# A change to a kernel

A Trainium2 kernel in raw Bass. Each change is traced through the code before it is run; then its result is given, and at the end why.

## The inputs

From the reference program:

~~~python
kernel_name = 'mk_gps_d1_gnn_r16_56a22f'
~~~

The reference program's inputs, by name, type and shape:

~~~text
x: float32 [3125, 256]
src: int32 [103125]
dst: int32 [103125]
edge_attr_5: float32 [103125, 5]
node_type_19: int32 [3125]
L0_gnn_Wk: float32 [19, 256, 192]
L0_gnn_bk: float32 [19, 192]
L0_gnn_Wq: float32 [19, 256, 192]
L0_gnn_bq: float32 [19, 192]
L0_gnn_Wv: float32 [19, 256, 192]
L0_gnn_bv: float32 [19, 192]
L0_gnn_Wa: float32 [19, 512, 256]
L0_gnn_ba: float32 [19, 256]
L0_gnn_gamma: float32 [19, 256]
L0_gnn_beta: float32 [19, 256]
L0_gnn_w_time: float32 [32]
L0_gnn_b_time: float32 [32]
L0_mix_wq: float32 [256, 256]
L0_mix_bq: float32 [256]
L0_mix_wk: float32 [256, 256]
L0_mix_bk: float32 [256]
L0_mix_wv: float32 [256, 256]
L0_mix_bv: float32 [256]
L0_mix_wo: float32 [256, 256]
L0_mix_bo: float32 [256]
L0_ffn_gate_w: float32 [256, 16]
L0_ffn_gate_b: float32 [16]
L0_ffn_w1: float32 [16, 256, 512]
L0_ffn_b1: float32 [16, 512]
L0_ffn_w2: float32 [16, 512, 256]
L0_ffn_b2: float32 [16, 256]
L0_ffn_gamma: float32 [256]
L0_ffn_beta: float32 [256]
~~~

## The kernel

This version passes the check below. Parts that the changes do not touch are left out, as marked.

~~~python
from contextlib import ExitStack, contextmanager
import numpy as np
import concourse.bass as bass
from concourse import mybir
F32 = mybir.dt.float32
BF16 = mybir.dt.bfloat16
I32 = mybir.dt.int32
U8 = mybir.dt.uint8
ALU = mybir.AluOpType
ACT = mybir.ActivationFunctionType
AX = mybir.AxisListType
P = 128
N = 3125
D = 256
NB = (N + P - 1) // P
NP = NB * P
# ... lines 17 to 26 left out
HI = NP // LO + 1
# ... lines 28 to 33 left out
TYPES = 19
# ... lines 35 to 40 left out
QKV = 2 * PROJ + DK
# ... lines 42 to 49 left out
EXPERTS = 16
FF = 512
FC = FF // P
# ... lines 53 to 55 left out
TT = (NP + TYPES * (P - 1)) // P
# ... lines 57 to 59 left out
class Chain:
    def __init__(self, eng, sem):
        self.eng, self.sem, self.n, self.term = eng, sem, 0, 0
# ... lines 63 to 66 left out
    def post(self, ins):
        ins.then_inc(self.sem, 1)
        self.n += 1
        return self.n
# ... lines 71 to 83 left out
        self.eng, self.sem, self.step = eng, sem, step
# ... lines 85 to 98 left out
def bc(ap, axis, count):
    shape = list(ap.shape)
    shape.insert(axis, count)
    return ap.unsqueeze(axis).broadcast_to(shape)
def wait(eng, sem, value):
    if not isinstance(value, int) or value > 0:
        eng.wait_ge(sem, value)
# ... lines 106 to 122 left out
def places(nc, link, hot, total, run, fresh, within, tiles, own, past, numbers, place, tile_k, tile_ki):
    kinds, groups = total.shape[1], total.shape[2]
# ... lines 125 to 156 left out
AHEAD = 3
# ... lines 158 to 161 left out
def prepare(nc, a, dr, kp, sem):
    consts, ident, identb, iota, xn = kp["consts"], kp["ident"], kp["identb"], kp["iota"], kp["xn"]
    iota_b, pidx = kp["iota_b"], kp["pidx"]
    wbig = kp["wbig"]
    rloc, isl, fn_i, node2, spot = kp["rloc"], kp["isl"], kp["fn_i"], kp["node2"], kp["spot"]
    tplace, tile_t, tile_ti = kp["tplace"], kp["tile_t"], kp["tile_ti"]
    lo_d, rec_d, msg_d, kvq_d, typed_d, typed_out_d, mix_d, flg_d, f2_d, part_d, bias_d = (
        dr[n] for n in ("lo", "rec", "msg", "kvq", "typed", "typed_out", "mix", "flg", "f2", "part", "bias"))
    with ExitStack() as ctx:
        def sb(name, shape, dt=F32):
            return ctx.enter_context(nc.sbuf_tensor(name, shape, dt))
# ... lines 173 to 218 left out
        same = [ring([DIRS, GB, P], BF16) for _ in range(2)]
# ... lines 220 to 229 left out
        before = sb("before", [P, P])
# ... lines 231 to 256 left out
        brow = [xt([QKV]) for _ in range(AHEAD)]
        row = [xt([D]) for _ in range(AHEAD)]
        rowT = xt([2, P])
# ... lines 260 to 304 left out
        psM = psK + psE
        psH = [psO[0], psO[1]]
        s_iota = sem("s_iota")
        s_clear = sem("s_clear")
# ... lines 309 to 422 left out
        def _(sp):
# ... lines 424 to 428 left out
            sp.wait_ge(s_clear, 1)
# ... lines 430 to 437 left out
            for n, w in enumerate(("w_time", "b_time")):
                sp.dma_start(wrow[:, n, :], a["L0_gnn_" + w].rearrange("(o n) -> o n", o=1)).then_inc(s_wrow, 16)
# ... lines 440 to 450 left out
            sp.dma_start(typed_d.rearrange("(p n) c -> p n c", p=P), bc(zero[:, 0:D], 1, TT)).then_inc(s_zero, 16)
# ... lines 452 to 458 left out
            def low_load(g):
                wait(sp, s_olt, g - 1)
                for d in range(DIRS):
                    sp.dma_start(lorow[g % 2][half(d), :, :].rearrange("p b e -> p (b e)"),
                                 lo_d[d, g * GB * P:(g + 1) * GB * P].rearrange("(o n) -> o n", o=1).broadcast_to([LO, GB * P])).then_inc(s_low[g % 2], 16)
            def tile_load(n):
# ... lines 465 to 468 left out
                kind = sp.value_load(tile_ti[0:1, n:n + 1], min_val=0, max_val=TYPES - 1)
# ... lines 470 to 474 left out
                sp.dma_start(brow[u], bias_d[bass.ds(kind, 1), :].broadcast_to([P, QKV])).then_inc(s_wt[u], 16)
# ... lines 476 to 480 left out
            for g in range(ROUNDS):
                if g + 2 < GROUPS:
                    low_load(g + 2)
                if g == LN_AT - 2:
                    sp.wait_ge(s_logs, 3)
                    sp.wait_ge(s_clear, 2)
# ... lines 487 to 507 left out
            for to, w in ((mkv[:, :, 0, :], "wk"), (mkv[:, :, 1, :], "wv"), (mq, "wq"), (mo_w, "wo")):
                sp.dma_start(to, a["L0_mix_" + w].rearrange("(c p) o -> p c o", p=P)).then_inc(s_mw, 16)
            sp.dma_start(mb[:, 0:2], a["L0_mix_bq"].rearrange("(c p) -> p c", p=P), allow_slow_non_contiguous=True).then_inc(s_mw, 16)
            for n, w in enumerate(("bk", "bv", "bo")):
                sp.dma_start(mbr[:, n, :], a["L0_mix_" + w].rearrange("(o d) -> o d", o=1).broadcast_to([P, D])).then_inc(s_mw, 16)
# ... lines 513 to 525 left out
        def _(pool):
# ... lines 527 to 534 left out
            def back_rows(b):
                u = b % BACKS
                wait(pool, s_bout[u], 16 * (b // BACKS))
                pool.indirect_dma_start(out=back[:, u, :], out_offset=None, in_=typed_out_d,
                                        in_offset=bass.IndirectOffsetOnAxis(ap=tplace[:, b:b + 1], axis=0)).then_inc(s_back[u], 16)
            for g in range(GROUPS):
                if g == TYPED_AT:
                    pool.wait_ge(s_place, 1)
                    pool.wait_ge(s_zero, 16 * 4)
                    for b in range(NB):
                        pool.indirect_dma_start(out=typed_d, out_offset=bass.IndirectOffsetOnAxis(ap=tplace[:, b:b + 1], axis=0),
                                                in_=xn[:, b, :], in_offset=None).then_inc(s_typed, 16)
                pool.wait_ge(s_pos, g + 1)
                wait(pool, s_scat[g % 3], 16 * GB * (g // 3))
                for t in range(g * GB, g * GB + GB):
                    pool.indirect_dma_start(out=rec_d, out_offset=bass.IndirectOffsetOnAxis(ap=pos1[:, t:t + 1], axis=0),
                                            in_=stage[:, t, :], in_offset=None).then_inc(s_scat[g % 3], 16)
            for u in range(2):
                pool.wait_ge(s_tout[u], 16 * (TT // 2))
# ... lines 554 to 559 left out
        def _(act):
# ... lines 561 to 601 left out
            def turn_rows(n):
                act.wait_ge(s_turned, n + 1)
                wait(act, s_tmm, n)
                nc.scalar.copy(rowT[:, :, :].rearrange("p c n -> p (c n)"), psT0[:, 0:D]).then_inc(s_rowT, 1)
# ... lines 606 to 680 left out
        def _(dve):
            link = Chain(dve, s_dve)
            nc.vector.memset(typ_i[:, :], 0)
            nc.vector.memset(attr[:, KEYS - 1, :], 0.0).then_inc(s_clear, 1)
# ... lines 685 to 692 left out
            nc.vector.tensor_scalar(identb[:, :], iota[:, 0:P], pidx[:, :], None, ALU.is_equal).then_inc(s_const, 1)
# ... lines 694 to 698 left out
            nc.vector.tensor_scalar(ident[:, :], iota[:, 0:P], pidx[:, :], None, ALU.is_equal).then_inc(s_const, 1)
# ... lines 700 to 743 left out
            nc.vector.scalar_tensor_tensor(stage_i[:, :, 4], hiT[:, :, 1], float(LO), loT[:, :, 1], ALU.mult, ALU.add).then_inc(s_other, 1)
# ... lines 745 to 757 left out
            def low_hot(g):
                dve.wait_ge(s_low[g % 2], 32 * (g // 2 + 1))
                wait(dve, s_rank, 2 * (g - 2))
                nc.vector.tensor_scalar(olt[g % 3][:, :, :], lorow[g % 2][:, :, :], p64[:, :], None, ALU.is_equal).then_inc(s_olt, 1)
# ... lines 762 to 771 left out
            def low_part(g):
# ... lines 773 to 775 left out
                nc.vector.tensor_tensor(ilo[u][:, :, :], by_batch(past_it[u]), ihi[u][:, :, :], ALU.subtract).then_inc(s_ilo, 1)
# ... lines 777 to 801 left out
            def tile_out(n):
# ... lines 803 to 806 left out
                nc.vector.tensor_tensor(kvrow[u][:, PROJ + TD:KVQ], psK0[:, PROJ:QKV], brow[n % AHEAD][:, PROJ:QKV], ALU.add).then_inc(s_kvrow, 1)
# ... lines 808 to 811 left out
            for g in range(ROUNDS):
# ... lines 813 to 828 left out
                if g == LN_AT - 3:
                    dve.wait_ge(s_logs, 3)
                    dve.wait_ge(s_lod, 64)
                    nc.vector.memset(xn[:, NB - 1, :], 0.0).then_inc(s_clear, 1)
# ... lines 833 to 836 left out
                if g == TYPE_AT:
# ... lines 838 to 843 left out
                    nc.vector.tensor_tensor(hot_t, bc(typ[:, :], 2, TYPES), bc(iota[:, 0:TYPES], 1, NB), ALU.is_equal).then_inc(s_hot, 1)
# ... lines 845 to 859 left out
            for h in range(NH):
# ... lines 861 to 864 left out
                nc.vector.tensor_scalar(fot[h % 2][:, T1:T1 + T2], iota_b[:, 0:T2], where[:, 3, h:h + 1], None, ALU.is_equal).then_inc(s_fo, 1)
# ... lines 866 to 902 left out
            to, end, slot = ftmp[:, 0, :], ftmp[:, 1, :], ftmp2[:, 0, :]
# ... lines 904 to 981 left out
            for t in range(-1, QT):
# ... lines 983 to 986 left out
                if t >= 0:
                    for b in range(4 * t, 4 * t + queried(t) // P):
                        dve.wait_ge(s_ops, b + 1)
                        wait(dve, s_mout[b % 4], 16 * (b // 4))
                        nc.vector.tensor_tensor(mo[b % 4], psM[b % 4][:, 0:D], mbr[:, 2, :], ALU.add).then_inc(s_mo, 1)
        @block.tensor
        def _(pe):
# ... lines 994 to 1041 left out
            def rank(g, j):
# ... lines 1043 to 1051 left out
                to = [psO[2 * d + c][:, at:at + HI] for d in range(DIRS)]
# ... lines 1053 to 1076 left out
            for g in range(ROUNDS):
# ... lines 1078 to 1088 left out
                if g == TYPE_AT:
# ... lines 1090 to 1092 left out
                    nc.tensor.matmul(psT0[:, 0:NB * TYPES], ones[:, :], hot_flat, start=True, stop=True).then_inc(s_pst, 1)
# ... lines 1094 to 1135 left out
            pe.wait_ge(s_kvrow, TT)
# ... lines 1137 to 1199 left out
def pass_one(nc, a, dr, kp, sem):
    ident, iota, pidx, wbig = kp["ident"], kp["iota"], kp["pidx"], kp["wbig"]
    rloc, isl, fn_i = kp["rloc"], kp["isl"], kp["fn_i"]
    rec_d, msg_d, kvq_d, flg_d, part_d = (dr[n] for n in ("rec", "msg", "kvq", "flg", "part"))
    with ExitStack() as ctx:
# ... lines 1205 to 1240 left out
        WA = kp["WA"]
# ... lines 1242 to 1274 left out
        s_z = sem("s_z1")
# ... lines 1276 to 1291 left out
        def _(sp):
            wa = a["L0_gnn_Wa"]
            zeros = [(dr[n], lo, min(lo + 4, count)) for n, count in (("typed2", TT),) for lo in range(0, count, 4)]
            def side_load(k):
                half, (c, lo, hi, at) = k // 5, PIECES[k % 5]
                to = WA[lo:hi, c, :, :] if half == 0 else raw[lo:hi, :, :]
                if k >= 8:
                    sp.wait_ge(s_wsum, 4)
                sp.dma_start(to, wa[:, half * D + at:half * D + at + hi - lo, :].rearrange("t i o -> i t o")).then_inc(s_wa, 16)
            def side_zero(k):
                to, lo, hi = zeros[k]
                sp.dma_start(to[lo * P:hi * P, :].rearrange("(t p) d -> p t d", p=P), bc(empty[:, :], 1, hi - lo)).then_inc(s_empty, 16)
# ... lines 1304 to 1314 left out
            def load_lines(q):
                if 0 <= q < sets:
                    u, n, ts = q % LINES, count(q), slice(q * SET1, q * SET1 + count(q))
                    wait(sp, s_misl, (q - LINES + 1) * SET1)
                    sp.dma_start(lines[u][:, 0:n, :], flg_d[0, ts, 0, :].unsqueeze(0).broadcast_to([P, n, P])).then_inc(s_line[u], 16)
                    sp.dma_start(flags[u][:, 0:n, :, :], flg_d[0, ts, 1:3, :].unsqueeze(0).broadcast_to([HEADS, n, 2, P])).then_inc(s_line[u], 16)
# ... lines 1321 to 1323 left out
            def step(s):
# ... lines 1325 to 1335 left out
                if ok(t):
# ... lines 1337 to 1339 left out
                    sp.dma_start(win[u][:, :], kvq_d[bass.ds(first, P), :]).then_inc(s_win[u], 16)
                t = s - 2
                if ok(t):
                    sp.wait_ge(s_ev, t + 1)
                    wait(sp, s_st, 16 * t)
                    to = sp.value_load(fn_i[0:1, 1, 0, t:t + 1], min_val=0, max_val=NP + T1)
                    sp.dma_start(part_d[bass.ds(to, P), :], wout[t % 4][:, :]).then_inc(s_st, 16)
# ... lines 1347 to 1350 left out
        def _(pool):
            def step(s):
                t = s + 2
                if ok(t):
# ... lines 1355 to 1358 left out
                    for j in range(W):
                        pool.indirect_dma_start(out=kv[u][:, j, :], out_offset=None, in_=kvq_d,
                                                in_offset=bass.IndirectOffsetOnAxis(ap=at[:, j, 4:5], axis=0)).then_inc(s_kv[u], 16)
                t = s - 1
                if ok(t):
# ... lines 1364 to 1366 left out
                    for j in range(W):
                        pool.indirect_dma_start(out=msg_d, out_offset=bass.IndirectOffsetOnAxis(ap=at[:, j, 5:6], axis=0),
                                                in_=stg[t % 4][:, j, :], in_offset=None).then_inc(s_sent[t % 4], 16)
# ... lines 1370 to 1373 left out
        def _(act):
            turn = -6.283185
            act.wait_ge(s_set, 1)
            def step(s):
                t = s - 1
                if ok(t):
                    act.wait_ge(s_z, t + 1)
# ... lines 1381 to 1411 left out
        def _(dve):
# ... lines 1413 to 1419 left out
            def side_sum(k):
                c, lo, hi = k // 4, (k % 4) * 5, min(TYPES, (k % 4) * 5 + 5)
                dve.wait_ge(s_wa, 128 if c == 0 else 160)
                nc.vector.tensor_tensor(WA[:, c, lo:hi, :], WA[:, c, lo:hi, :], raw[:, lo:hi, :], ALU.add).then_inc(s_wsum, 1)
            def step(s):
# ... lines 1425 to 1429 left out
                if ok(t):
                    dve.wait_ge(s_whole, t + 1)
                    flat = fr[t % 3][:, :, :, :].rearrange("p s e d -> p (s e d)")
                    nc.vector.scalar_tensor_tensor(flat, flat, -MAGIC, psP[t % 2][:, 0:W * 3 * TD], ALU.add, ALU.subtract).then_inc(s_fr, 1)
                t = s + 2
                if ok(t):
                    dve.wait_ge(*line_here(t))
                    wait(dve, s_ctr, t - 1)
                    nc.vector.tensor_scalar(ohT[t % 2][:, :], line[t % (LINES * SET1)][:, :], pidx[:, :], None, ALU.is_equal).then_inc(s_ohT, 1)
# ... lines 1439 to 1470 left out
                if ok(t):
# ... lines 1472 to 1477 left out
                    have_prod = link.post(nc.vector.tensor_tensor(prod[:, :, 0, DK - TD:DK], q[:, :, DK - TD:DK], e[:, :, HEADS:HEADS + TD], ALU.mult))
# ... lines 1479 to 1485 left out
                    nc.vector.tensor_tensor(z[u][:, :, :], attp[u][:, :, :], bc(m_ps[u][:, 0:HEADS], 1, W), ALU.subtract).then_inc(s_z, 1)
# ... lines 1487 to 1490 left out
        def _(pe):
            pe.wait_ge(s_set, 1)
            def step(s):
# ... lines 1494 to 1515 left out
                if ok(t):
# ... lines 1517 to 1519 left out
                    wait(pe, s_z, t - 1)
# ... lines 1521 to 1536 left out
def pass_two(nc, dr, kp, sem):
# ... lines 1538 to 1541 left out
    with ExitStack() as ctx:
# ... lines 1543 to 1567 left out
        s_z = sem("s_z")
# ... lines 1569 to 1581 left out
        def _(sp):
            whole = T1 // SET
            for lo, hi, done in ((0, SOON, s_soon), (SOON, whole, s_flag)):
                for i in range(SET):
                    sp.dma_start(flag[i * HEADS:(i + 1) * HEADS, lo:hi, :, :].rearrange("h q k n -> h q (k n)"),
                                 flg_d[1, lo * SET:hi * SET, 1:3, :].rearrange("(q t) k n -> t q (k n)", t=SET)[i:i + 1].broadcast_to([HEADS, hi - lo, 2 * P])).then_inc(done, 16)
            for i in range(T1 % SET):
                t = whole * SET + i
                sp.dma_start(flag[i * HEADS:(i + 1) * HEADS, SETS - 1, :, :].rearrange("h k n -> h (k n)"),
                             flg_d[1, t:t + 1, 1:3, :].rearrange("o k n -> o (k n)").broadcast_to([HEADS, 2 * P])).then_inc(s_flag, 16)
        @block.gpsimd
        def _(pool):
            for t in range(T1):
                u = t % OUTS
                pool.wait_ge(s_ev, t + 1)
                pool.indirect_dma_start(out=part_d, out_offset=bass.IndirectOffsetOnAxis(ap=spot[:, t:t + 1], axis=0),
                                        in_=wout[u][:, :], in_offset=None).then_inc(s_st[u], 16)
# ... lines 1599 to 1601 left out
        def _(act):
# ... lines 1603 to 1609 left out
            def weights(q):
# ... lines 1611 to 1613 left out
                act.wait_ge(s_z, q + 1)
# ... lines 1615 to 1631 left out
        def _(dve):
# ... lines 1633 to 1637 left out
            def forward(q):
# ... lines 1639 to 1644 left out
                return link.post(nc.vector.tensor_tensor_scan(fwd[q % 2][0:n, :], flag[0:n, q, 0, :], top_ps[q % 2][0:n, 0:P], -BIG, ALU.min, ALU.max))
# ... lines 1646 to 1650 left out
            def scores(q):
# ... lines 1652 to 1655 left out
                nc.vector.tensor_tensor(z[u][:, 0:n, :, :], msg[q % MSGS][:, 0:n, :, 0:HEADS], bc(m, 2, W), ALU.subtract).then_inc(s_z, 1)
                wait(dve, s_agg, (q - MSGS + 1) * SET)
                nc.vector.tensor_tensor(mi[q % MSGS][:, 0:n, 0:HEADS], m, bc(isl[:, 1, q * SET:q * SET + n], 2, HEADS), ALU.mult).then_inc(s_mi, 1)
            def weigh(q, t):
                wait(dve, s_agg, t - 1)
                nc.vector.tensor_scalar(oh[t % 2][:, :], iota[:, 0:P], rloc[:, 1, t:t + 1], None, ALU.is_equal)
# ... lines 1662 to 1686 left out
        def _(pe):
# ... lines 1688 to 1710 left out
            for q in range(SETS):
# ... lines 1712 to 1716 left out
                    add_up(q, t)
                if more:
                    turn_back(q + 1)
                for t in ts[2:]:
# ... lines 1721 to 1726 stand in the diff
    share, place, tile_e, tile_ei = (kp[n] for n in ("share", "place", "tile_e", "tile_ei"))
    tplace, tile_t, tile_ti, types = (kp[n] for n in ("tplace", "tile_t", "tile_ti", "types"))
    WA, big, agg = kp["WA"], kp["big"], xn
# ... lines 1730 to 1732 left out
    with ExitStack() as ctx:
        def sb(name, shape, dt=F32):
            return ctx.enter_context(nc.sbuf_tensor(name + "_p", shape, dt))
# ... lines 1736 to 1753 left out
        off = first(DIRS, T2)
        spare = carver(tail)
        hots = [spare(DIRS, 3, P) for _ in range(2)]
# ... lines 1757 to 1767 stand in the diff
        third = carver(WA[:, :, :, :].rearrange("p c t d -> p (c t d)"))
        lg, l2, t1 = (third(NB, EXPERTS) for _ in range(3))
        hot = third(TOP, NB, EXPERTS)
# ... lines 1771 to 1774 left out
        own = third(TOP * NB)
        gs = third(8, NB)
        rel = sb("rel", [P, NB, DIRS, 3])
# ... lines 1778 to 1784 stand in the diff
        stats = sb("stats", [P, G5, 6])
        mean_var = sb("mean_var", [P, NB, 2])
        rstd = sb("rstd", [P, NB])
# ... lines 1788 to 1792 left out
        before = sb("before2", [P, P])
        ones = sb("ones2", [P, P])
        psX = [ps(f"psX{i}", [P, 512]) for i in range(2)]
        psM = ps("psM", [P, 512])
        psG = [ps(f"psG{i}", [P, 2, 512]) for i in range(2)]
        psT = [v[:, 0:D].rearrange("p (c n) -> p c n", c=2) for v in psX]
        psL = psM
# ... lines 1800 to 1805 stand in the diff
        s_store = [sem(f"s_store{i}") for i in range(TYS)]
        s_r = [sem(f"s_r{g}") for g in range(NB // G5)]
        s_ends = sem("s_ends")
# ... lines 1809 to 1818 left out
        s_z = sem("s_z")
        s_c = sem("s_c")
        s_part2 = sem("s_part2")
        s_oh = sem("s_oh")
        s_g = sem("s_g")
# ... lines 1824 to 1836 stand in the diff
        s_y = sem("s_y")
        s_var = sem("s_var")
        s_dev = sem("s_dev")
        s_ty = sem("s_ty")
# ... lines 1841 to 1854 left out
        def group(g):
            return slice(g * G5, g * G5 + G5)
        def flat(v):
            return v.rearrange("p b d -> p (b d)")
        @block.sync
# ... lines 1860 to 1876 stand in the diff
                sp.dma_start(row[i], typed2_d[2 * q * P:2 * (q + 1) * P, :].rearrange("(t p) d -> p t d", p=P)).then_inc(s_row[i], 16)
            def node_rows(g):
                lo, hi = g * G5, min(g * G5 + G5, NB - 1)
                sp.dma_start(x1[:, lo:hi, :], a["x"][lo * P:hi * P, :].rearrange("(b p) d -> p b d", p=P)).then_inc(s_x[g], 16)
                if hi == NB - 1:
                    sp.wait_ge(s_pad, 1)
                    sp.dma_start(x1[0:LAST, NB - 1, :], a["x"][(NB - 1) * P:N, :]).then_inc(s_x[g], 16)
# ... lines 1884 to 1891 stand in the diff
            for q in range(RING):
                sum_rows(q)
            for q in range(TT // 2):
                more = q + RING < TT // 2
                if more:
                    sum_rows(q + RING)
                if q % 2 == 1 and q // 2 < NB // G5:
# ... lines 1899 to 1909 stand in the diff
                sp.wait_ge(s_x2, (g + 1) * G5)
                sp.dma_start(x2_d[g * G5 * P:(g + 1) * G5 * P, :].rearrange("(b p) d -> p b d", p=P), xn[:, group(g), :]).then_inc(s_x2st, 16)
            sp.wait_ge(s_w2, 16 * EXPERTS)
# ... lines 1913 to 1928 stand in the diff
            for b in range(NB):
                pool.indirect_dma_start(out=agg[:, b, :], out_offset=None, in_=typed_out_d,
                                        in_offset=bass.IndirectOffsetOnAxis(ap=tplace[:, b:b + 1], axis=0)).then_inc(s_r[b // G5], 16)
        @block.scalar
        def _(act):
            for d in range(DIRS):
                for k in range(2):
                    act.dma_start(ends[d * HEADS:(d + 1) * HEADS, k, :],
                                  f2_d[d * R2 + k:d * R2 + k + R2].rearrange("(o n) -> o n", o=1).broadcast_to([HEADS, R2])).then_inc(s_ends, 16)
# ... lines 1938 to 1941 left out
            act.wait_ge(s_z, 1)
            nc.scalar.activation(c, c, ACT.Exp, scale=SCALE).then_inc(s_c, 1)
            def turned(t):
                act.wait_ge(s_turned, t + 1)
                wait(act, s_mm, t - 1)
                nc.scalar.copy(rowT[t % 2], psT[t % 2]).then_inc(s_rowT, 1)
            def deviation(t):
                act.wait_ge(s_var, t + 1)
                nc.scalar.activation(dev[t % 2][:, :], mv[t % 2][:, 1:2], ACT.Sqrt, bias=consts[:, 0:1]).then_inc(s_dev, 1)
            def store(t):
                act.wait_ge(s_ty, t + 1)
                act.dma_start(typed_out_d[t * P:(t + 1) * P, :], ty[t % TYS]).then_inc(s_store[t % TYS], 16)
            turned(0)
            for t in range(TT):
                if t + 1 < TT:
# ... lines 1957 to 1960 left out
            store(TT - 1)
# ... lines 1962 to 1965 left out
            for g in range(NB // G5):
                act.wait_ge(s_var2, g + 1)
                nc.scalar.activation(rstd[:, group(g)], mean_var[:, group(g), 1], ACT.Sqrt, bias=consts[:, 0:1]).then_inc(s_std2, 1)
# ... lines 1969 to 1976 left out
        @block.vector
        def _(dve):
            link = Chain(dve, s_dve)
# ... lines 1980 to 1985 stand in the diff
            for d in range(DIRS):
                dve.wait_ge(s_part[d], 16)
                link(nc.vector.tensor_scalar(off[:, d, :], part[:, d, :, PAYW - 1], BIG, -BIG, ALU.mult, ALU.add))
# ... lines 1989 to 1994 left out
            def one_hots(b):
                nc.vector.tensor_tensor(hots[b % 2].rearrange("p d j n -> p (d j) n"), bc(iota[:, 0:P], 1, DIRS * 3),
                                        bc(rel[:, b, :, :].rearrange("p d j -> p (d j)"), 2, P), ALU.is_equal).then_inc(s_oh, 1)
# ... lines 1998 to 2001 left out
            nc.vector.tensor_tensor(c.rearrange("p t d h -> p (t d h)"), me.rearrange("p t d h -> p (t d h)"), psM[:, 0:T2 * DH], ALU.subtract).then_inc(s_z, 1)
            dve.wait_ge(s_c, 1)
            for k in range(3):
                ts = slice(k * THIRD, k * THIRD + THIRD)
# ... lines 2006 to 2010 left out
            for b in range(NB):
                u = b % 2
                g = psG[u]
                dve.wait_ge(s_g, b + 1)
                link(nc.vector.tensor_scalar(den[u][:, :, :], g[:, :, 0:HEADS], 1e-16, None, ALU.add))
                link(nc.vector.reciprocal(den[u][:, :, :], den[u][:, :, :]))
                wait(dve, s_agg, b - 1)
                weighted = link.post(nc.vector.tensor_tensor(val[u].rearrange("p k (h d) -> p k h d", h=HEADS),
                                                             g[:, :, HEADS:HEADS + VW].rearrange("p k (h d) -> p k h d", h=HEADS), bc(den[u][:, :, :], 3, DK), ALU.mult))
                nc.vector.tensor_reduce(agg[:, b, VW:D], g[:, :, HEADS + VW:MSG].rearrange("p k c -> p c k"), AX.X, ALU.add).then_inc(s_free, 1)
                if b + 2 < NB:
                    one_hots(b + 2)
                link.until(weighted)
                nc.vector.tensor_tensor(agg[:, b, 0:VW], val[u][:, 0, :], val[u][:, 1, :], ALU.add).then_inc(s_agg, 1)
# ... lines 2025 to 2050 stand in the diff
                g = (t - 9) // 4
# ... lines 2052 to 2069 stand in the diff
                link.until(have)
                for i in range(G5):
                    last = nc.vector.bn_aggr(mean_var[:, g * G5 + i, :], stats[:, i, :])
                last.then_inc(s_var2, 1)
                dve.wait_ge(s_var2, g + 1)
            def scale_of(g):
# ... lines 2076 to 2082 stand in the diff
            dve.wait_ge(s_lg, NB)
            dve.wait_ge(s_small, 32)
            link(nc.vector.tensor_tensor(lg, psL[:, 0:NB * EXPERTS].rearrange("p (b e) -> p b e", e=EXPERTS), bc(gb[:, :], 1, NB), ALU.add))
            exb = bc(ex, 1, NB)
            def first_best(src, best, number, hot):
                link(nc.vector.tensor_reduce(best, src, AX.X, ALU.max))
                link(nc.vector.tensor_tensor(t1, src, bc(best, 2, EXPERTS), ALU.is_equal))
                link(nc.vector.tensor_scalar(t1, t1, -100.0, 100.0, ALU.mult, ALU.add))
                link(nc.vector.tensor_tensor(t1, t1, exb, ALU.add))
                link(nc.vector.tensor_reduce(number, t1, AX.X, ALU.min))
                link(nc.vector.tensor_tensor(hot, exb, bc(number, 2, EXPERTS), ALU.is_equal))
# ... lines 2094 to 2097 left out
            nc.vector.tensor_tensor(gs[:, 2, :], gs[:, 4, :], gs[:, 0, :], ALU.subtract).then_inc(s_gap, 1)
            dve.wait_ge(s_exp, 1)
            link(nc.vector.tensor_scalar(gs[:, 6, :], gs[:, 3, :], 1.0, None, ALU.add))
            link(nc.vector.reciprocal(share[:, 0, :], gs[:, 6, :]))
# ... lines 2102 to 2109 left out
        def _(pe):
# ... lines 2111 to 2118 left out
            for t in range(T2):
                mm = nc.tensor.transpose(psM[:, t * DH:(t + 1) * DH], meT[:, t * P:(t + 1) * P], ident[0:DH, 0:DH])
            mm.then_inc(s_m, 1)
            for b in range(NB):
# ... lines 2123 to 2125 left out
                for d in range(DIRS):
                    for j in range(3):
                        mm = nc.tensor.matmul(psG[b % 2][:, d, 0:MSG], hots[b % 2][:, d, j, :], part[:, d, b + j, 0:MSG], start=j == 0, stop=j == 2)
                mm.then_inc(s_g, 1)
            def turn(t):
                pe.wait_ge(s_row[(t // 2) % RING], 16 * (t // 2 // RING + 1))
                wait(pe, s_rowT, t - 1)
                for k in range(2):
                    mm = nc.tensor.transpose(psT[t % 2][:, k, :], row[(t // 2) % RING][:, t % 2, k * P:(k + 1) * P], ident[:, :])
                mm.then_inc(s_turned, 1)
# ... lines 2136 to 2141 stand in the diff
                if t + 1 < TT:
# ... lines 2143 to 2152 stand in the diff
                for k in range(2):
# ... lines 2154 to 2160 stand in the diff
                    turn_x2(b + 1)
                pe.wait_ge(s_tTs, b + 1)
                for k in range(2):
                    mm = nc.tensor.matmul(psL[:, b * EXPERTS:(b + 1) * EXPERTS], x2T[b % 2][:, k, :], gw[:, k, :], start=k == 0, stop=k == 1)
                mm.then_inc(s_lg, 1)
            pe.wait_ge(s_y, TT)
            for k, (done, value) in enumerate(((s_hot, 1), (s_gap, 1))):
                pe.wait_ge(done, value)
# ... lines 2169 to 2174 left out
def experts(nc, a, dr, kp, sem, out):
    consts, ident, xn, iota, pidx = (kp[n] for n in ("consts", "ident", "xn", "iota", "pidx"))
    share, place, tile_ei = kp["share"], kp["place"], kp["tile_ei"]
    x2_d, back_d = dr["x2"], dr["back"]
    with ExitStack() as ctx:
        def sb(name, shape, dt=F32):
            return ctx.enter_context(nc.sbuf_tensor(name + "_x", shape, dt))
# ... lines 2182 to 2193 left out
        x1, second, W2 = whole(NB, D), whole(NB, D), whole(EXPERTS, FC, D)
        back = W2.rearrange("p e c d -> p (e c d)")[:, 0:NB * TOP * D].rearrange("p (b c d) -> p b c d", b=NB, c=TOP)
        room = carver(kp["WA"][:, :, :, :].rearrange("p c t d -> p (c t d)"))
# ... lines 2197 to 2199 left out
        rowT = [room(2, P) for _ in range(2)]
        hT = [room(FC, P) for _ in range(2)]
        y = [room(D) for _ in range(ROWS)]
        gamma, beta = room(D), room(D)
# ... lines 2204 to 2207 left out
        early = carver(second.rearrange("p b d -> p (b d)"))
# ... lines 2209 to 2217 left out
        psB = ps("psB", [P, FC, P])
        psS = ps("psS", [P, 512])
        psY = [ps(f"psY4{i}", [P, 512]) for i in range(2)]
# ... lines 2221 to 2247 left out
        def _(sp):
            sp.dma_start(b1[:, :], a["L0_ffn_b1"]).then_inc(s_b1, 16)
            sp.dma_start(gamma, a["L0_ffn_gamma"].rearrange("(o e) -> o e", o=1).broadcast_to([P, D])).then_inc(s_w, 16)
            sp.dma_start(beta, a["L0_ffn_beta"].rearrange("(o e) -> o e", o=1).broadcast_to([P, D])).then_inc(s_w, 16)
            def load(t):
                i = t % SENT
                e = sp.value_load(tile_ei[0:1, t:t + 1], min_val=0, max_val=EXPERTS - 1)
                wait(sp, s_h, t - SENT + 1)
                sp.dma_start(w1[i], a["L0_ffn_w1"][bass.ds(e, 1), :, :].rearrange("e (c p) f -> p (e c) f", p=P)).then_inc(s_w1[i], 16)
                wait(sp, s_ycopy, t - SENT + 1)
                sp.dma_start(b2row[i], a["L0_ffn_b2"][bass.ds(e, 1), :].broadcast_to([P, D])).then_inc(s_b2[i], 16)
# ... lines 2259 to 2266 left out
            for g in range(NB // G5):
                sp.wait_ge(s_final, g + 1)
                lo, hi = g * G5, min(g * G5 + G5, NB - 1)
                sp.dma_start(out[lo * P:hi * P, :].rearrange("(b p) d -> p b d", p=P), second[:, lo:hi, :]).then_inc(s_out, 16)
            sp.dma_start(out[(NB - 1) * P:N, :], second[0:LAST, NB - 1, :]).then_inc(s_out, 16)
            sp.wait_ge(s_out, 16 * (NB // G5 + 1))
        @block.gpsimd
        def _(pool):
            def fetch(t):
                i = t % ROWS
                wait(pool, s_turned, t - ROWS + 1)
                pool.indirect_dma_start(out=row[i], out_offset=None, in_=x2_d,
                                        in_offset=bass.IndirectOffsetOnAxis(ap=come[:, t:t + 1], axis=0)).then_inc(s_row[i], 16)
# ... lines 2280 to 2282 left out
            for t in range(NT):
# ... lines 2284 to 2286 left out
                pool.indirect_dma_start(out=back_d, out_offset=bass.IndirectOffsetOnAxis(ap=go[:, t:t + 1], axis=0),
                                        in_=y[t % ROWS], in_offset=None).then_inc(s_store[t % ROWS], 16)
        @block.scalar
        def _(act):
            act.wait_ge(s_bT, 1)
            nc.scalar.copy(b1T, psB[:, :, 0:EXPERTS]).then_inc(s_b1T, 1)
            act.wait_ge(s_b1T, 1)
            def relu(t):
                i = t % 2
                e = act.value_load(tile_ei[0:1, t:t + 1], min_val=0, max_val=EXPERTS - 1)
                act.wait_ge(s_h, t + 1)
                wait(act, s_y, t - 1)
                for f in range(FC):
                    last = nc.scalar.activation(hT[i][:, f, :], psH[i][:, f, :], ACT.Relu, bias=b1T[:, f, bass.ds(e, 1)])
# ... lines 2301 to 2303 left out
            for g in range(NB // G5):
                blocks = slice(g * G5, g * G5 + G5)
# ... lines 2306 to 2308 left out
                for b in range(g * G5, g * G5 + G5):
                    last = nc.scalar.activation(second[:, b, :], xn[:, b, :], ACT.Identity, bias=shift[:, b:b + 1], scale=rstd[:, b:b + 1])
                last.then_inc(s_unit, 1)
        @block.vector
        def _(dve):
# ... lines 2314 to 2318 left out
            link(nc.vector.tensor_scalar(slot[:, 0:1], pidx[:, :], 2.0, 1.0, ALU.mult, ALU.add))
            for c in range(TOP):
                have = link.post(nc.vector.tensor_scalar(code[:, c * NB:(c + 1) * NB], iota[:, 0:NB], 2.0 * P, slot[:, 0:1], ALU.mult, ALU.add))
            link.until(have)
            link(nc.vector.tensor_scalar(code[:, NB:TOP * NB], code[:, NB:TOP * NB], 1.0, None, ALU.add))
            for k in range(FIVES):
                u, q = k % 2, slice(k * G5, (k + 1) * G5)
                wait(dve, s_slot, k - 1)
                have = link.post(nc.vector.tensor_tensor(hi_hot[u], bc(iota[:, 0:NT], 1, G5), bc(hi[:, q], 2, NT), ALU.is_equal))
                nc.vector.tensor_tensor(lo_hot[u], bc(iota[:, 0:P], 1, G5), bc(lo[:, q], 2, P), ALU.is_equal)
# ... lines 2329 to 2334 left out
            link(nc.vector.tensor_scalar(dump, dump, float(P), pidx[:, :], ALU.mult, ALU.add))
# ... lines 2336 to 2343 left out
            def turn(t):
                dve.wait_ge(s_turned, t + 1)
                wait(dve, s_h, t - 1)
                nc.vector.tensor_copy(rowT[t % 2], psT[t % 2]).then_inc(s_rowT, 1)
            def take(t):
# ... lines 2349 to 2351 left out
                nc.vector.tensor_tensor(y[t % ROWS], psY[t % 2][:, 0:D], b2row[t % SENT], ALU.add).then_inc(s_ycopy, 1)
# ... lines 2353 to 2359 left out
            link(nc.vector.tensor_tensor(x1, x1, bc(beta, 1, NB), ALU.add))
            def add_up(g):
                dve.wait_ge(s_back[g], 16)
                for c in range(TOP):
                    for b in range(g * G5, g * G5 + G5):
                        have = link.post(nc.vector.scalar_tensor_tensor(xn[:, b, :], back[:, b, c, :], share[:, c, b:b + 1], xn[:, b, :], ALU.mult, ALU.add))
                    link.until(have)
                for i in range(G5):
                    have = link.post(nc.vector.bn_stats(stats[:, i, :], xn[:, g * G5 + i, :]))
# ... lines 2369 to 2372 left out
            def scale_of(g):
                blocks = slice(g * G5, g * G5 + G5)
                dve.wait_ge(s_std, g + 1)
                link(nc.vector.reciprocal(rstd[:, blocks], rstd[:, blocks]))
                nc.vector.scalar_tensor_tensor(shift[:, blocks], mean_var[:, blocks, 0], -1.0, rstd[:, blocks], ALU.mult, ALU.mult).then_inc(s_shift, 1)
            def close(g):
                blocks = slice(g * G5, g * G5 + G5)
                dve.wait_ge(s_unit, g + 1)
                link(nc.vector.tensor_tensor(second[:, blocks, :], second[:, blocks, :], bc(gamma, 1, G5), ALU.mult))
                nc.vector.tensor_tensor(second[:, blocks, :], second[:, blocks, :], x1[:, blocks, :], ALU.add).then_inc(s_final, 1)
# ... lines 2383 to 2389 left out
        def _(pe):
# ... lines 2391 to 2396 left out
            def first_layer(t):
# ... lines 2398 to 2401 left out
                for f in range(FC):
                    for c in range(2):
                        mm = nc.tensor.matmul(psH[i][:, f, :], w1[t % SENT][:, c, f * P:(f + 1) * P], rowT[i][:, c, :], start=c == 0, stop=c == 1)
# ... lines 2405 to 2431 left out
def build(nc, a, out):
    with ExitStack() as whole:
        def keep(name, shape, dt=F32):
            return whole.enter_context(nc.sbuf_tensor(name, shape, dt))
# ... lines 2436 to 2461 left out
            "tile_t": keep("tile_t", [P, TT]),
            "tile_ti": keep("tile_ti", [P, TT], I32),
# ... lines 2464 to 2520 left out
~~~

## The check

Each version is built for the chip and then run in the instruction-level simulator with its race detector on. The run must end, and the outputs must be finite and agree with the reference within bounds. A version can fail by a data race, a semaphore race, a deadlock, NaN or inf, wrong values, a read of memory that it has not written, or a refusal by the build. The simulator fills memory that was never written with NaN and refuses most reads of bytes that still belong to an earlier tile. The race detector takes semaphore waits and drains, with what follows from them, as order. Queue order serves between TensorE's matmuls and transposes, except in the row-tile case below; on another engine it does not order a compute instruction's write after an earlier compute instruction's read, whatever the distance. It also counts as data races, when nothing orders them, two engines on one PSUM bank and 32-partition quadrant, reads included; two matmuls from different row tiles of one tiling mode into one bank and quadrant; and two Pool instructions in which different Q7 cores both read or both write the same 16 partitions, the cores being counted from each operand's start partition. A wait on an engine's compute instruction covers its earlier compute instructions. Most reads of SBUF or PSUM bytes last written under another tensor's name are refused, padding included.

## Change 1, to the kernel above

~~~diff
--- before.py
+++ after.py
@@ -1721,6 +1721,9 @@
                     add_up(q, t)
 RING = 3
 TYS = 4
+KIND_BUFS = 4
+SPLITS = 3
+STRIDE3 = 32
 G5 = 5
 def finish(nc, a, dr, kp, sem):
     consts, ident, iota, xn, pidx, node2 = (kp[n] for n in ("consts", "ident", "iota", "xn", "pidx", "node2"))
@@ -1757,11 +1760,11 @@
         val = [spare(DIRS, VW) for _ in range(2)]
         second = carver(big)
         x1 = second(NB, D)
-        gam = second(NB, D)
+        second(NB, D)
         W2 = second(EXPERTS, FC, D)
         over = carver(W2.rearrange("p e c d -> p (e c d)"))
         mix = over(NB, D)
-        bet = over(NB, D)
+        over(NB, D)
         row = [over(2, D) for _ in range(RING)]
         rowT = [over(2, P) for _ in range(2)]
         ty = [over(D) for _ in range(TYS)]
@@ -1778,7 +1781,10 @@
         base = sb("base", [P, NB])
         den = [sb(f"den{i}", [P, DIRS, HEADS]) for i in range(2)]
         xrow = [sb(f"xrow{i}", [P, 2, D]) for i in range(RING)]
-        brow = [sb(f"brow{i}", [P, D]) for i in range(2 * RING)]
+        rows3 = sb("rows3", [SPLITS * STRIDE3, 3 * D])
+        pieces = sb("pieces", [SPLITS * STRIDE3, 3 * D], BF16)
+        kinds = [sb(f"kinds{i}", [SPLITS * STRIDE3, P], BF16) for i in range(KIND_BUFS)]
+        number = sb("number", [SPLITS * STRIDE3, 1])
         st = [sb(f"st{i}", [P, 6]) for i in range(2)]
         mv = [sb(f"mv{i}", [P, 2]) for i in range(2)]
         dev = [sb(f"dev{i}", [P, 1]) for i in range(2)]
@@ -1800,6 +1806,7 @@
         psY = [psG[i][:, 0, :] for i in range(2)]
         psP = [psG[i][:, 0, :] for i in range(2)]
         psN = [psG[i][:, 1, :] for i in range(2)]
+        psB = [psG[0][:, 1, :], psG[1][:, 1, :], psM]
         s_part = [sem(f"s_part{d}") for d in range(DIRS)]
         s_row = [sem(f"s_row{i}") for i in range(RING)]
         s_xrow = [sem(f"s_xrow{i}") for i in range(RING)]
@@ -1824,13 +1831,13 @@
         s_free = sem("s_free")
         s_agg = sem("s_agg")
         s_scat = sem("s_scat")
-        s_bet = sem("s_bet")
-        s_gam = sem("s_gam")
+        s_clear = sem("s_clear")
+        s_rows3 = sem("s_rows3")
+        s_split = sem("s_split")
+        s_kind = sem("s_kind")
+        s_aff = sem("s_aff")
         s_xm1 = sem("s_xm1")
         s_pad = sem("s_pad")
-        s_xm = sem("s_xm")
-        s_brow = [sem(f"s_brow{i}") for i in range(2 * RING)]
-        s_xb = sem("s_xb")
         s_turned = sem("s_turned")
         s_rowT = sem("s_rowT")
         s_mm = sem("s_mm")
@@ -1860,17 +1867,16 @@
         def _(sp):
             for d in range(DIRS):
                 sp.dma_start(part[:, d, :, :], part_d[d * KROWS:d * KROWS + R2, :].rearrange("(t p) c -> p t c", p=P)).then_inc(s_part[d], 16)
+            sp.wait_ge(s_clear, 1)
+            for k in range(SPLITS):
+                for n, name in enumerate(("ba", "gamma", "beta")):
+                    sp.dma_start(rows3[k * STRIDE3:k * STRIDE3 + TYPES, n * D:(n + 1) * D], a["L0_gnn_" + name]).then_inc(s_rows3, 16)
             sp.dma_start(gw[:, :, :], a["L0_ffn_gate_w"].rearrange("(c p) e -> p c e", p=P)).then_inc(s_small, 16)
             sp.dma_start(gb[:, :], a["L0_ffn_gate_b"].rearrange("(o e) -> o e", o=1).broadcast_to([P, EXPERTS])).then_inc(s_small, 16)
             def x_rows(q):
                 i = q % RING
                 wait(sp, s_y, 2 * (q - RING + 1))
                 sp.dma_start(xrow[i][:, :, :], typed_d[2 * q * P:2 * (q + 1) * P, :].rearrange("(t p) d -> p t d", p=P)).then_inc(s_xrow[i], 16)
-            def bias_row(t):
-                i = t % (2 * RING)
-                kind = sp.value_load(tile_ti[0:1, t:t + 1], min_val=0, max_val=TYPES - 1)
-                wait(sp, s_xb, t - 2 * RING + 1)
-                sp.dma_start(brow[i][:, :], a["L0_gnn_ba"][bass.ds(kind, 1), :].broadcast_to([P, D])).then_inc(s_brow[i], 16)
             def sum_rows(q):
                 i = q % RING
                 wait(sp, s_turned, 2 * (q - RING + 1))
@@ -1884,8 +1890,6 @@
                 sp.dma_start(mix[:, group(g), :], mix_d[g * G5 * P:(g + 1) * G5 * P, :].rearrange("(b p) d -> p b d", p=P)).then_inc(s_x[g], 16)
             for q in range(RING):
                 x_rows(q)
-                for t in range(2 * q, 2 * q + 2):
-                    bias_row(t)
             sp.wait_ge(s_g, NB)
             sp.wait_ge(s_agg, NB)
             sp.wait_ge(s_scat, 16 * NB)
@@ -1899,11 +1903,9 @@
                     node_rows(q // 2)
                 if more:
                     x_rows(q + RING)
-                    for t in range(2 * (q + RING), 2 * (q + RING) + 2):
-                        bias_row(t)
             for i in range(TYS):
                 sp.wait_ge(s_store[i], 16 * len(range(i, TT, TYS)))
-            sp.wait_ge(s_xm, NB // G5)
+            sp.wait_ge(s_xm1, NB // G5)
             for e in range(EXPERTS):
                 sp.dma_start(W2[:, e, :, :], a["L0_ffn_w2"][e, :, :].rearrange("(c p) f -> p c f", p=P)).then_inc(s_w2, 16)
             for g in range(NB // G5):
@@ -1913,16 +1915,20 @@
             sp.wait_ge(s_x2st, 16 * (NB // G5))
         @block.gpsimd
         def _(pool):
+            nc.gpsimd.memset(rows3[:, :], 0.0).then_inc(s_clear, 1)
+            pool.wait_ge(s_rows3, 16 * 3 * SPLITS)
+            nc.gpsimd.tensor_copy(pieces[:, :], rows3[:, :]).then_inc(s_split, 1)
+            for n, k in enumerate((1, 2, 2)):
+                ks = slice(k * STRIDE3, (k + 1) * STRIDE3)
+                pool.wait_ge(s_split, 2 * n + 1)
+                nc.gpsimd.tensor_tensor(rows3[ks, :], rows3[ks, :], pieces[ks, :], ALU.subtract).then_inc(s_split, 1)
+                pool.wait_ge(s_split, 2 * n + 2)
+                nc.gpsimd.tensor_copy(pieces[ks, :], rows3[ks, :]).then_inc(s_split, 1)
             for b in range(NB):
                 pool.wait_ge(s_agg, b + 1)
                 pool.indirect_dma_start(out=typed2_d, out_offset=bass.IndirectOffsetOnAxis(ap=tplace[:, b:b + 1], axis=0),
                                         in_=agg[:, b, :], in_offset=None).then_inc(s_scat, 16)
             pool.wait_ge(s_g, NB)
-            for n, (to, name, done) in enumerate(((bet, "beta", s_bet), (gam, "gamma", s_gam))):
-                for b in range(NB):
-                    wait(pool, s_mm, (n * NB + b) * 3 // 4)
-                    pool.indirect_dma_start(out=to[:, b, :], out_offset=None, in_=a["L0_gnn_" + name],
-                                            in_offset=bass.IndirectOffsetOnAxis(ap=types[:, b:b + 1], axis=0)).then_inc(done, 16)
             pool.wait_ge(s_scat, 16 * NB)
             for i in range(TYS):
                 pool.wait_ge(s_store[i], 16 * len(range(i, TT, TYS)))
@@ -1980,6 +1986,9 @@
             nc.vector.memset(ones[:, :], 1.0)
             nc.vector.tensor_scalar(before[:, :], iota[:, 0:P], pidx[:, :], None, ALU.is_gt)
             link(nc.vector.tensor_scalar(base[:, :], iota[:, 0:NB], float(P), None, ALU.mult))
+            for k in range(SPLITS):
+                ks = slice(k * STRIDE3, (k + 1) * STRIDE3)
+                nc.vector.tensor_scalar(number[ks, :], pidx[ks, :], float(-k * STRIDE3), None, ALU.add)
             for d in range(DIRS):
                 for j in range(3):
                     nc.vector.tensor_tensor(rel[:, :, d, j], node2[:, d, j:j + NB], base[:, :], ALU.subtract)
@@ -2025,26 +2034,27 @@
             nc.vector.memset(x1[:, NB - 1, :], 0.0).then_inc(s_pad, 1)
             def add_group(g, other, done):
                 nc.vector.tensor_tensor(x1[:, group(g), :], x1[:, group(g), :], other[:, group(g), :], ALU.add).then_inc(done, 1)
-            def add_bias(t):
-                i, x = t % (2 * RING), xrow[(t // 2) % RING][:, t % 2, :]
-                dve.wait_ge(s_xrow[(t // 2) % RING], 16 * (t // 2 // RING + 1))
-                dve.wait_ge(s_brow[i], 16 * (t // (2 * RING) + 1))
-                nc.vector.tensor_tensor(x, x, brow[i][:, :], ALU.add).then_inc(s_xb, 1)
+            def kinds_of(t):
+                nc.vector.tensor_tensor(kinds[t % KIND_BUFS][:, :], bc(tile_t[0:SPLITS * STRIDE3, t], 1, P), bc(number[:, 0], 1, P), ALU.is_equal).then_inc(s_kind, 1)
             def norm(t):
                 dve.wait_ge(s_dev, t + 1)
-                link(nc.vector.reciprocal(dev[t % 2][:, :], dev[t % 2][:, :]))
-                nc.vector.tensor_scalar(ty[t % TYS], ty[t % TYS], mv[t % 2][:, 0:1], dev[t % 2][:, :], ALU.subtract, ALU.mult).then_inc(s_ty, 1)
-            add_bias(0)
+                dve.wait_ge(s_aff, t + 1)
+                b = psB[t % 3]
+                link.post(nc.vector.reciprocal(dev[t % 2][:, :], dev[t % 2][:, :]))
+                link(nc.vector.scalar_tensor_tensor(ty[t % TYS], ty[t % TYS], mv[t % 2][:, 0:1], b[:, 0:D], ALU.subtract, ALU.mult))
+                nc.vector.scalar_tensor_tensor(ty[t % TYS], ty[t % TYS], dev[t % 2][:, :], b[:, D:2 * D], ALU.mult, ALU.add).then_inc(s_ty, 1)
+            for t in range(KIND_BUFS):
+                kinds_of(t)
             for t in range(TT):
                 u, w = t % 2, t % TYS
-                if t + 1 < TT:
-                    add_bias(t + 1)
                 dve.wait_ge(s_mm, t + 1)
-                dve.wait_ge(s_xb, t + 1)
+                dve.wait_ge(s_xrow[(t // 2) % RING], 16 * (t // 2 // RING + 1))
                 wait(dve, s_store[w], 16 * (t // TYS))
                 nc.vector.tensor_tensor(ty[w], psY[u][:, 0:D], xrow[(t // 2) % RING][:, t % 2, :], ALU.add).then_inc(s_y, 1)
                 if t >= 1:
                     norm(t - 1)
+                if t >= 1 and t - 1 + KIND_BUFS < TT:
+                    kinds_of(t - 1 + KIND_BUFS)
                 dve.wait_ge(s_y, t + 1)
                 link(nc.vector.bn_stats(st[u][:, :], ty[w]))
                 nc.vector.bn_aggr(mv[u][:, :], st[u][:, :]).then_inc(s_var, 1)
@@ -2052,18 +2062,9 @@
                 if t >= 9 and (t - 9) % 4 == 0 and g < NB // G5:
                     dve.wait_ge(s_x[g], 16 * (2 if g < NB // G5 - 1 else 3))
                     add_group(g, mix, s_xm1)
-                g = (t - TT + 14) // 2
-                if t >= TT - 14 and t % 2 == TT % 2 and g < NB // G5:
-                    if g == 0:
-                        dve.wait_ge(s_bet, 16 * NB)
-                        dve.wait_ge(s_xm1, NB // G5)
-                    add_group(g, bet, s_xm)
             norm(TT - 1)
             def residual(g):
-                if g == 0:
-                    dve.wait_ge(s_gam, 16 * NB)
                 dve.wait_ge(s_r[g], 16 * G5)
-                link(nc.vector.tensor_tensor(agg[:, group(g), :], agg[:, group(g), :], gam[:, group(g), :], ALU.mult))
                 link(nc.vector.tensor_tensor(x1[:, group(g), :], x1[:, group(g), :], agg[:, group(g), :], ALU.add))
                 for i in range(G5):
                     have = link.post(nc.vector.bn_stats(stats[:, i, :], x1[:, g * G5 + i, :]))
@@ -2076,7 +2077,7 @@
                 dve.wait_ge(s_std2, g + 1)
                 link(nc.vector.reciprocal(rstd[:, group(g)], rstd[:, group(g)]))
                 nc.vector.scalar_tensor_tensor(shift[:, group(g)], mean_var[:, group(g), 0], -1.0, rstd[:, group(g)], ALU.mult, ALU.mult).then_inc(s_shift, 1)
-            dve.wait_ge(s_xm, NB // G5)
+            dve.wait_ge(s_xm1, NB // G5)
             for g in range(NB // G5):
                 residual(g)
                 scale_of(g)
@@ -2136,6 +2137,8 @@
             pe.wait_ge(s_meTc, CUTS)
             pe.wait_ge(s_small, 32)
             pe.wait_ge(s_free, NB)
+            pe.wait_ge(s_z, 1)
+            pe.wait_ge(s_split, 7)
             turn(0)
             for t in range(TT):
                 u = t % 2
@@ -2143,10 +2146,14 @@
                     turn(t + 1)
                 kind = pe.value_load(tile_ti[0:1, t:t + 1], min_val=0, max_val=TYPES - 1)
                 wait(pe, s_y, t - 1)
+                pe.wait_ge(s_kind, t + 1)
+                nc.tensor.matmul(psY[u][:, 0:D], kinds[t % KIND_BUFS][:, :], pieces[:, 0:D], start=True, stop=False)
                 pe.wait_ge(s_rowT, t + 1)
                 for k in range(2):
-                    mm = nc.tensor.matmul(psY[u][:, 0:D], rowT[u][:, k, :], WA[:, k, bass.ds(kind, 1), :].rearrange("p t d -> p (t d)"), start=k == 0, stop=k == 1)
+                    mm = nc.tensor.matmul(psY[u][:, 0:D], rowT[u][:, k, :], WA[:, k, bass.ds(kind, 1), :].rearrange("p t d -> p (t d)"), start=False, stop=k == 1)
                 mm.then_inc(s_mm, 1)
+                wait(pe, s_ty, t - 2)
+                nc.tensor.matmul(psB[t % 3][:, 0:2 * D], kinds[t % KIND_BUFS][:, :], pieces[:, D:3 * D], start=True, stop=True).then_inc(s_aff, 1)
             def turn_x2(b):
                 pe.wait_ge(s_x2, b + 1)
                 wait(pe, s_tTs, b - 1)
@@ -2154,7 +2161,7 @@
                     mm = nc.tensor.transpose(psT[b % 2][:, k, :], xn[:, b, k * P:(k + 1) * P], ident[:, :])
                 mm.then_inc(s_tT, 1)
             pe.wait_ge(s_rowT, TT)
-            pe.wait_ge(s_z, 1)
+            pe.wait_ge(s_ty, TT)
             turn_x2(0)
             for b in range(NB):
                 if b + 1 < NB:
~~~

### Trace

1. Hunks in order.
- Constants `KIND_BUFS = 4`, `SPLITS = 3`, `STRIDE3 = 32`.
- `gam` and `bet` lose their names; the carving stays.
- `brow` (6 × 1 KiB) goes. New: `rows3` [96, 768] fp32, `pieces` [96, 768] bf16, four `kinds` [96, 128] bf16, `number` [96, 1].
- `psB = [psG[0][:,1,:], psG[1][:,1,:], psM]`.
- Semaphores `s_bet`, `s_gam`, `s_xm`, `s_brow`, `s_xb` go; `s_clear`, `s_rows3`, `s_split`, `s_kind`, `s_aff` come.
- SP: nine loads into `rows3`; `bias_row` removed; the W2 gate becomes `s_xm1`.
- Pool: memset, split into bf16 pieces; gamma and beta gathers removed.
- DVE: `number`, `kinds_of`, new `norm`, bet and gam steps removed.
- PE: waits on `s_z`, `s_split`, `s_kind`, `s_ty`; a bias matmul opens the `psY` group; an affine matmul writes `psB`.

2. Space and names. New bytes per partition: 3072 + 1536 + 1024 + 4 = 5636, against 6144 removed, so SBUF shrinks and no PSUM tensor is added. `s_clear = sem("s_clear")` repeats a string that `prepare` also passes to `sem`. The body of `sem` is left out, so whether a repeated string is refused or shares a count cannot be read. The printed lines reuse `sem("s_z")` in `pass_two` and `finish`, yet `pass_one` uses `"s_z1"`. This stays open.

3. `rows3` loads. The memset posts `s_clear` = 1 and SP waits for it. Nine DMAs write partitions 0–18, 32–50 and 64–82 in disjoint column thirds, and Pool waits for 16·3·3 = 144, the full count. Rows 19–31 of each block hold the memset's zeros, so every byte is written under its own name.

4. The split on Pool. The full copy posts `s_split` = 1. For n = 0 (partitions 32–63): wait 1, subtract → 2, wait 2, copy → 3. For n = 1 (64–95): wait 3, → 4, → 5. For n = 2: wait 5, → 6, → 7. Every Pool instruction waits for its predecessor, which also removes the Q7 core conflict, and PE waits for 7. Values: block 0 is p0 = bf16(x); block 1 is bf16(x − p0); block 2 after n = 1 is the same p1 with `rows3` = x − p0, and after n = 2 it is bf16(x − p0 − p1). The sum recovers x to about fp32 precision. Both inputs of each subtract start on the same partition, and no PSUM operand reaches Pool.

5. `number` and `kinds`. `number[ks] = pidx − 32k` gives 0..31 per block, with starts 0, 32, 64. These three writes carry no increment, but the later `link(...)` on `off` and the `link.until(weighted)` waits are on later DVE instructions and cover them before `kinds_of(0)`. Both inputs of `kinds_of` start at partition 0. The one-hot needs `tile_t` to hold the kind on partitions 0–95; it is declared [P, TT] and its writer in `places` is left out.

6. Is a `kinds` slot overwritten while PE reads it? At t = 1, `kinds_of(4)` writes slot 0, read by PE's bias and affine matmuls of tile 0. Just before, `norm(0)` ran `dve.wait_ge(s_aff, 1)`, posted by the affine matmul of tile 0, the last reader. With TT = (3200 + 19·127)//128 = 43, the last call is `kinds_of(42)` at t = 39, after `s_aff ≥ 39`, which covers tile 38 in slot 2. `s_kind` reaches 4 + 39 = 43, and PE waits up to 43.

7. `psY` group. `psY[u]` is the first bank of `psG[u]`, and `psB[0]`, `psB[1]` are the second banks. The bias matmul has `start=True` after `wait(pe, s_y, t - 1)`, which covers DVE's read for tile t − 2. It contracts over 96 partitions from 0 and the next two over 128; all start at row 0 on one queue. Its operands are both bf16, and the output is 256 fp32 columns. The affine matmul's `start=True` clears only its own bank, and 512 columns fill exactly one bank.

8. `psB` ring. PE writes `psB[t % 3]` after `wait(pe, s_ty, t - 2)`. At t = 3 it waits for 1, the end of `norm(0)`, reader of `psB[0]`. At t = 42 it waits for 40, the end of `norm(39)`. First uses: banks of `psG` were read by the aggregation loop, and `pe.wait_ge(s_free, NB)` covers the last reduce and the earlier `weighted` multiply. `psM` was read by the instruction posting `s_z`, now waited for before the loop. After the loop, `pe.wait_ge(s_ty, TT)` precedes the `psL` writes and the `psN` writes. While DVE reads `psB[(t−1) % 3]`, PE writes `psB[t % 3]` or `psY`, which are other banks.

9. Inside `norm(t)`. The reciprocal is posted without a wait; the next instruction reads `mv`, `ty` and `b`, not `dev`, and `link` waits on it, covering the reciprocal before the third instruction reads `dev`. Each `scalar_tensor_tensor` has one PSUM tensor input. Is the in-place write of `ty[t]` ordered after `bn_stats` read it? `link(bn_stats)` waited on trip t. `mv[u]` is read after `s_dev ≥ t + 1`, which follows `s_var` and `bn_aggr`. `mv[u]` is rewritten on trip t + 2: `norm(t)` read it on trip t + 1, and `link(bn_stats)` there covers it. ACT rewrites `dev[t % 2]` after `s_var ≥ t + 3`, later than the third instruction. The maths is (y − mean)·gamma·rstd + beta, with gamma in columns 0:D of `b` since `pieces[:, D:3D]` is gamma then beta.

10. Deadlock? PE on trip t needs `s_kind ≥ t + 1` (issued on DVE trip t − 3), `s_y ≥ t − 1` and `s_ty ≥ t − 2` (DVE trip t − 2). DVE trip t needs `s_mm ≥ t + 1` and `s_aff ≥ t`. No cycle forms. Pool's split depends only on SP's early loads.

11. Removed waits. `add_bias` carried the `s_xrow` wait, now placed before the add. `x_rows` still waits on `s_y`, the only reader of `xrow`. `add_group` runs at t = 9, 13, 17, 21, 25 for G5 groups 0–4, so `s_xm1` reaches 5 = NB//G5. W2 overlays `mix`, `row`, `rowT` and `ty`: SP waits for `s_xm1` = 5 and all stores, and the last store follows `s_ty` = 43, hence `s_mm` = 43 and every transpose. `residual` is preceded by `dve.wait_ge(s_xm1, 5)`, ordering the `x1` writes. Pool's gathers into `agg` still follow `s_scat` and `s_store`; the dropped `s_mm` waits are implied by the stores.

12. Weighing. No printed line shows a certain fault. Possible ones rest on unseen lines: the repeated `"s_clear"` string and the partitions of `tile_t`. The riskiest new access is the affine matmul into `psB[t % 3]`, closed by `wait(pe, s_ty, t - 2)` and, for `psM`, by `pe.wait_ge(s_z, 1)`. The version is expected to pass.

Verdict before the run: it passes the check (chance of passing: 70 in 100).

### Result

The version failed with a data race.

~~~text
RaceCondition: Serialization hazard (Pool instruction with Q7 core 0 reading SBUF partitions 64-79 then Pool instruction with Q7 core 4 reading SBUF partitions 64-79): the earlier instruction is Pool instruction #2908 and engine Pool is only synchronized with Pool instructions through #2907 when the current instruction issues; two Q7 cores both reading, or both writing, the same 16 SBUF partitions at the same time can corrupt data and hang the Pool engine (seen on trn2 hardware). Make the Pool engine wait for the earlier instruction's completion before it issues the current one.
Earlier instruction:
I-59215 :  PL TensorCopy wait:S[s_split_4]>=6 out=[dt.bfloat16@pieces_p_set+49152:[[768, 32], [1, 768]]] in=[dt.float32@rows3_p_set+49152:[[768, 32], [1, 768]]]  update:S[s_split_4]++1
Current instruction:
I-59219 :  PL DMACopy out=[dt.float32@typed_rows2_set:[[256, 5632], [1, 256]]] in=[dt.float32@xn_set:[[6400, 128], [1, 256]], dt.int32@tplace_set:[[25, 128], [1, 1]], R[Pool_last_index_59217]] queue=qPoolDynamic mode=Copy oob_is_err=True cce_op=AluOpType.bypass single_packet=False ant_dge_precooked=False  update:S[s_scat_4]+=16
~~~

## Trying a fix

The message names Pool's last piece copy, which waits for s_split >= 6 and adds the seventh count, and then the first indirect DMA of agg into typed2_d. The copy's rows3 operand starts at partition 64, so Q7 core 0 reads partitions 64-79. The DMA reads its offsets from all 128 partitions of `tplace`, so core 4 reads the same sixteen. Between them stands only pool.wait_ge(s_agg, b + 1), which counts DVE work that never waited for the split. The change's loop waits before each subtract and copy but never after the last copy, so step 4's claim stops short of the next Pool instruction. PE's wait for 7 orders PE alone. Pool must wait for s_split at 7 before the DMA loop; one wait there covers every later DMA.

~~~diff
--- before.py
+++ after.py
@@ -1925,4 +1925,5 @@
                 pool.wait_ge(s_split, 2 * n + 2)
                 nc.gpsimd.tensor_copy(pieces[ks, :], rows3[ks, :]).then_inc(s_split, 1)
+            pool.wait_ge(s_split, 7)
             for b in range(NB):
                 pool.wait_ge(s_agg, b + 1)
~~~

The split posts 1 + 3·2 = 7 counts, so a Pool wait for 7 completes with the last copy and puts it before every agg DMA. The count is reachable without any later Pool work, so no deadlock follows, and no memory is added. The remaining risk is a second fault behind this one, in the partitions of tile_t, the values of the mixed bf16 and fp32 group or the psB ring; the printed waits make that less likely than a pass. Chance of passing: 84 in 100.

The patched version passed the check.

The pass confirms that the missing wait was the only fault the check could find; the patched version was not run on a chip. `pool.wait_ge(s_split, 7)` cures the fault by real completion order and keeps the whole change. It gives up only the overlap of the last piece copy with the first scatter of `agg`. The printed lines show no second pair to mend.

## Why change 1 failed

The deciding rule comes from the check and the message: Q7 cores are counted from each operand's start partition, and two Pool instructions need share no tensor to conflict. An operand that starts at 64 and one that starts at 0 and covers all 128 partitions therefore put different cores on the same sixteen partitions. Before the change `finish` had no split on Pool, so no such pair existed there.

The message says this can corrupt data and hang Pool on trn2. The Trainium skill's "GPSIMD Engine Reference" confirms that consecutive Pool instructions are no barrier between cores. Harm on a chip: not run.

The trace in hindsight. Step 4 went wrong: "Every Pool instruction waits for its predecessor, which also removes the Q7 core conflict, and PE waits for 7." That holds for the seven instructions posting `s_split`, but the last copy's successor on Pool was never visited. PE's wait was taken as closing the chain. The diff printed that successor directly under the loop.

Step 12's "No printed line shows a certain fault" was therefore false. Step 10 has one slip: `s_kind ≥ t + 1` is posted on DVE trip t − 3 only for t ≥ 4, the first four coming before the loop. Step 8 names too few banks: while DVE runs `norm(t - 1)`, PE may already be on trip t + 1 and write `psB[(t + 1) % 3]`, which is also a bank other than the one that DVE reads.

Step 6's `TT` = 43 is also false, because it takes the printed formula as final although the lines after it are left out. The message gives `typed_rows2`, the scatter's `typed2_d`, 5632 = 44·128 rows, and loading tiles in `TT // 2` pairs needs an even `TT`, so `TT` is 44. The last call is then `kinds_of(43)` at t = 40, after `s_aff ≥ 40`, `s_kind` reaches 4 + 40 = 44, and the counts of 43 in step 11 are 44; the ordering arguments hold with 44.

The two open suspicions, the repeated `"s_clear"` and the partitions of `tile_t`, stand unchanged in the patched version, which passed.

To carry over. When a change adds Pool instructions, compare the start partition of each operand with those of the Pool instructions before and after it, an indirect DMA on another tensor included. Where different Q7 cores both read or both write the same 16 partitions, the later instruction must be ordered after the earlier one's completion, by a wait on its semaphore or on something that follows from it, or by an explicit drain of Pool. A wait by another engine on that count does not by itself order Pool.
